# A change to a kernel

A Trainium2 kernel in raw Bass. Each change is traced through the code before it is run; then its result is given, and at the end why.

## The inputs

From the reference program:

~~~python
kernel_name = 'mk_vit_tower_postln_d1_tok_img1024_r4_00a1e9'
~~~

The reference program's inputs, by name, type and shape:

~~~text
x: float32 [8, 3, 256, 256]
L0_tok_scharr: float32 [2, 1, 3, 3]
L0_attn_A_log: float32 [64]
L0_attn_D: float32 [256]
L0_attn_C_re: float32 [256, 64]
L0_attn_C_im: float32 [256, 64]
L0_attn_log_dt: float32 [256]
L0_ffn_Wr1: float32 [256, 64]
L0_ffn_br1: float32 [64]
L0_ffn_Wr2: float32 [64, 8]
L0_ffn_br2: float32 [8]
L0_ffn_Ws1: float32 [256, 1024]
L0_ffn_bs1: float32 [1024]
L0_ffn_Ws2: float32 [1024, 256]
L0_ffn_bs2: float32 [256]
L0_ffn_We1: float32 [8, 256, 1024]
L0_ffn_be1: float32 [8, 1024]
L0_ffn_We2: float32 [8, 1024, 256]
L0_ffn_be2: float32 [8, 256]
~~~

## The kernel

This version passes the check below. Parts that the changes do not touch are left out, as marked.

~~~python
from contextlib import ExitStack
import concourse.bass as bass
import numpy as np
from concourse import mybir
F32 = mybir.dt.float32
F32R = mybir.dt.float32r
I32 = mybir.dt.int32
U32 = mybir.dt.uint32
ALU = mybir.AluOpType
ACT = mybir.ActivationFunctionType
X = mybir.AxisListType.X
P = 128
B, COLORS, L, M = 8, 3, 256, 256
LH = L // P
TILES = B * LH
PAIRS = B // 2
W2 = 2 * M
N_STATE = 64
MP = M // 2
Q = 32
NB = L // Q
GRAY = (0.2989, 0.587, 0.114)
EPS = 1e-5
TOKENS = B * L
E, K_TOP = 8, 2
I, IC = 1024, 8
PAIRS1 = IC // 2
R1 = M // 4
T = 256
SHARED = TOKENS // T
FIRST = 5
SLOTS = K_TOP * TOKENS // T + E - 1
LAST = FIRST + SLOTS
UNITS = SHARED + SLOTS
assert SLOTS % 2 == 1 and FIRST % 2 == 1 and FIRST < SHARED
SMALL = 9 * P + E * E + K_TOP * TILES + SLOTS * T // P
XM = M + 1
PARAMS = (("log_dt", MP), ("A_log", 1), ("taps", 18), ("seam_taps", 2), ("C_re", 2 * N_STATE))
XS_ROWS = (SLOTS + 1) * T
ZPARTS = 12
SOFT, GAP = 4, 21
def shape_constants():
    pos, freq = np.arange(P)[:, None], np.arange(P)[None, :]
    def waves(n, k):
        ang = np.pi * (n * (2 * k + 1) % (4 * P)) / (2 * P)
        return [np.cos(ang), -np.sin(ang)]
# ... lines 47 to 49 left out
    row, col = pos, freq
    bands = [(row - col == dy - 1) for dy in range(3)]
    ramp = np.broadcast_to(col, (P, P))
    seam = np.zeros((P, 2, P))
    seam[0:3, 0, P - 1] = 1
    seam[3:6, 1, 0] = 1
    upto = np.broadcast_to((np.arange(E)[None, :] <= np.arange(E)[:, None]).reshape(1, -1), (P, E * E))
    place = SLOTS * T + np.arange(K_TOP)[None, :, None] * TOKENS + np.arange(TILES) * P + pos[:, :, None]
    small = np.concatenate([np.stack(bands + [row == col, ramp], 1).reshape(P, -1), seam.reshape(P, -1),
                            row < col, np.ones((P, P)), upto, place.reshape(P, -1),
                            np.arange(SLOTS * T // P) * P + pos], 1)
    return np.ascontiguousarray(dft.reshape(P, -1), np.float32), np.ascontiguousarray(small, np.float32)
def front(nc, A, keep):
    xT, scratch = keep["xT"], keep["scratch"]
    hln = keep["hrow"][:, :, 0:M]
    small, eps_t, bank, wr1, br1 = keep["small"], keep["eps"], keep["bank"], keep["wr1"], keep["br1"]
    BAND = [small[:, i * P:(i + 1) * P] for i in range(3)]
    IDENT = small[:, 3 * P:4 * P]
    RAMP = small[:, 4 * P:5 * P]
    SEAM = [small[0:6, (5 + i) * P:(6 + i) * P] for i in range(2)]
    with ExitStack() as ctx:
        def sb(name, shape, dt=F32):
            return ctx.enter_context(nc.sbuf_tensor(name, shape, dt))
        def sem(name):
            return ctx.enter_context(nc.semaphore(name))
        NX = 3
        image = sb("image", [P, NX, COLORS, LH, M])
        gray = sb("gray", [P, LH, B, M + 2])
        edge_rows = sb("edge_rows", [6, B, M])
        dft = sb("dft", [P, 6, P])
        params = sb("params", [P, sum(n for _, n in PARAMS)])
        param, at = {}, 0
        for name, n in PARAMS:
            param[name] = params[:, at:at + n]
            at += n
        taps = param["taps"].rearrange("p (f y x) -> p f y x", f=2, y=3)
        seam_taps = param["seam_taps"][0:6]
        stencil = sb("stencil", [P, 2, 3, P])
        seam = sb("seam", [6, 2, 2, P])
        half_abs = sb("half_abs", [P, 2, 2, W2])
        h = sb("h", [P, LH, PAIRS, W2])
        log_dt, a_log = param["log_dt"], param["A_log"]
        a_exp = sb("a_exp", [P, 1])
        dt_exp = sb("dt_exp", [P, MP])
# ... lines 94 to 100 left out
        prod = sb("prod", [P, 3, 2, 2, W2])
# ... lines 102 to 105 left out
        sd = sb("sd", [P, TILES])
        rstd = sb("rstd", [P, TILES])
        shift = sb("shift0", [P, TILES])
        decay = keep["hrow"][:].rearrange("p t m -> p (t m)")[:, 0:MP * Q].rearrange("p (m q) -> p m q", q=Q)
        c_decay = scratch[:].rearrange("p (m h b) -> p m h b", h=2, b=NB)
        kq = xT[0:Q, 0, :].rearrange("q (b m) -> q b m", b=NB)
        r1T = scratch[0:R1, :]
        s_image = [sem(f"s_image{i}") for i in range(NX)]
        s_const, s_param, s_late = sem("s_const"), sem("s_param"), sem("s_late")
        s_pad = sem("s_pad")
        s_gray1 = sem("s_gray1")
        s_gray2 = sem("s_gray2")
        s_gray = sem("s_gray")
        s_rows = [sem(f"s_rows{i}") for i in range(PAIRS)]
        s_st0, s_stencil = sem("s_st0"), sem("s_stencil")
        s_edge = sem("s_edge")
        s_abs, s_h = sem("s_abs"), sem("s_h")
        s_exp0, s_dta, s_farg, s_far = sem("s_exp0"), sem("s_dta"), sem("s_farg"), sem("s_far")
# ... lines 124 to 135 left out
        EDGE = [bank[0], bank[1]]
        YB = [bank[2], bank[3]]
        XT = [YB] + 3 * [EDGE]
        HID = [bank[4], bank[5], bank[6], bank[4]]
        LOGITS = keep["logits"]
        KFB = YB
        SPECTRA = keep["psum"][:, 4:8, :]
        KSUM = [bank[4 + i] for i in range(4)]
        block = ctx.enter_context(nc.Block())
        @block.sync
        def _(sp):
            x = A["x"]
            def load_image(b):
                if b >= NX:
                    sp.wait_ge(s_gray, b - NX + 1)
                sp.dma_start(image[:, b % NX], x[b].rearrange("c (q p) m -> p (c q) m", p=P)
                             ).then_inc(s_image[b % NX], 16)
            def seam_rows(g):
                sp.wait_ge(s_pad, 2)
                sp.wait_ge(s_gray, 2 * g + 2)
                for k, (p, lh) in enumerate(((0, 1), (P - 1, 0))):
                    for dx in range(3):
                        sp.dma_start(edge_rows[3 * k + dx:3 * k + dx + 1, 2 * g:2 * g + 2, :],
                                     gray[p:p + 1, lh, 2 * g:2 * g + 2, dx:dx + M]).then_inc(s_rows[g], 16)
            sp.dma_start(small[:, 0:7 * P], A["small_table"][:, 0:7 * P]).then_inc(s_const, 16)
            for b in range(NX):
                load_image(b)
            seam_rows(0)
            load_image(3)
            load_image(4)
            seam_rows(1)
            load_image(5)
            sp.dma_start(keep["raw1"][:], A["W1"][E].rearrange("(c p) i -> p c i", p=P)).then_inc(keep["s_raw1"], 16)
            sp.dma_start(keep["raw2"][:], A["W2"][E].rearrange("(a p) c -> p a c", p=P)).then_inc(keep["s_raw2"], 16)
            load_image(6)
            seam_rows(2)
            load_image(7)
            seam_rows(3)
            n = zero.shape[1]
            sp.wait_ge(s_pad, 4)
            for i in range(ZPARTS):
                sp.dma_start(A["xs_d"].rearrange("(p r) c -> p (r c)", p=P)[:, i * n:(i + 1) * n], zero[:]
                             ).then_inc(keep["s_zero"], 16)
            sp.wait_ge(keep["s_zero"], ZPARTS * 16)
        @block.gpsimd
        def _(pool):
            pool.memset(gray[:, :, :, 0:1], 0.0).then_inc(s_pad, 1)
            pool.memset(gray[:, :, :, M + 1:M + 2], 0.0).then_inc(s_pad, 1)
            pool.memset(c_decay, 0.0).then_inc(s_cz, 1)
            pool.memset(eps_t[:], EPS).then_inc(s_pad, 1)
            pool.memset(zero[:], 0.0).then_inc(s_pad, 1)
            def sum_filters(n):
                g, lh = n // 2, n % 2
                pool.wait_ge(s_abs, 2 * n + 2)
                pool.tensor_tensor(h[:, lh, g, :], half_abs[:, lh, 0, :], half_abs[:, lh, 1, :],
                                   ALU.add).then_inc(s_h, 1)
            def sum_products(g, ks):
                spec = specs[g % 2]
                for k in ks:
                    pool.wait_ge(s_prod, 6 * g + 2 * k + 2)
                    if g == 1 and k == 0:
                        pool.wait_ge(s_gray, B)
                    if g >= 2 and k == 0:
                        pool.wait_ge(s_y, LH * (g - 1))
                    pool.tensor_tensor(spec[:, k, 0, :], prod[:, k, 0, 0, :], prod[:, k, 0, 1, :],
                                       ALU.subtract).then_inc(s_diff, 1)
                    pool.tensor_tensor(spec[:, k, 1, :], prod[:, k, 1, 0, :], prod[:, k, 1, 1, :],
                                       ALU.add).then_inc(s_diff, 1)
                    if k == 2:
                        pool.wait_ge(s_diff, 6 * g + 6)
                        pool.tensor_tensor(spec[:, 2], spec[:, 1], spec[:, 2], ALU.add).then_inc(s_spec, 1)
            for n in range(4):
                sum_filters(n)
            sum_products(0, (0, 1, 2))
            sum_filters(4)
            sum_products(1, (0, 1))
            sum_filters(5)
            sum_products(1, (2,))
            sum_products(2, (0,))
            sum_filters(6)
            sum_products(2, (1, 2))
            sum_filters(7)
            sum_products(3, (0, 1, 2))
        @block.scalar
        def _(act):
            act.dma_start(params[:], A["params"]).then_inc(s_param, 16)
            act.dma_start(small[:, 7 * P:], A["small_table"][:, 7 * P:]).then_inc(s_late, 16)
            act.dma_start(d_row[:], A["D"].rearrange("(a m) -> a m", a=1)).then_inc(s_late, 16)
            act.dma_start(dft[:].rearrange("p a b -> p (a b)"), A["dft_table"]).then_inc(s_late, 16)
            def gray_first(b):
                act.wait_ge(s_image[b % NX], 16 * (b // NX + 1))
                act.activation(gray[:, :, b, 1:M + 1], image[:, b % NX, 0], ACT.Copy,
                               scale=GRAY[0]).then_inc(s_gray1, 1)
            def abs_edges(n):
                for f in range(2):
                    act.wait_ge(s_edge, 2 * n + f + 1)
                    if n >= 2:
                        act.wait_ge(s_h, n - 1)
                    act.activation(half_abs[:, n % 2, f, :], EDGE[f], ACT.Abs, scale=0.5).then_inc(s_abs, 1)
            def deviation(g):
                act.wait_ge(s_mv, 4 * g + 4)
                act.activation(sd[:, 4 * g:4 * g + 4], mv[:, 4 * g:4 * g + 4, 1], ACT.Sqrt,
                               bias=eps_t[:, 0:1]).then_inc(s_sd, 1)
# ... lines 239 to 246 left out
            def copy_xt(g):
                for c in range(2):
                    act.wait_ge(s_xt, 2 * g + c + 1)
                    act.activation(xT[:, c, g * W2:(g + 1) * W2], XT[g][c], ACT.Copy).then_inc(s_xtc, 1)
            def relu(g):
                act.wait_ge(s_r1, g + 1)
                act.activation(r1T[:, g * W2:(g + 1) * W2], HID[g][0:R1, :], ACT.Relu,
                               bias=br1[:, 0:1]).then_inc(keep["s_relu"], 1)
            act.wait_ge(s_param, 16)
            gray_first(0)
            gray_first(1)
            act.activation(a_exp[:], a_log, ACT.Exp).then_inc(s_exp0, 1)
            act.activation(dt_exp[:], log_dt, ACT.Exp).then_inc(s_exp0, 1)
            act.wait_ge(s_farg, 1)
            act.activation(far[:], far[:], ACT.Exp, scale=float(Q)).then_inc(s_far, 1)
            for c in range(2):
                act.wait_ge(s_arg, c + 1)
                part = decay[:, c * MP // 2:(c + 1) * MP // 2, :]
                act.activation(part, part, ACT.Exp).then_inc(s_decay, 1)
            act.dma_start(wr1[:], A["Wr1"].rearrange("(c p) r -> p c r", p=P)).then_inc(s_early, 16)
            act.dma_start(br1[:], A["br1"].rearrange("(r a) -> r a", a=1)).then_inc(s_early, 16)
# ... lines 268 to 270 left out
            act.dma_start(keep["b2_rows"][:].rearrange("p e m -> p (e m)"),
                          A["b2"].rearrange("e m -> (e m)").partition_broadcast(P)).then_inc(s_early, 16)
            gray_first(2)
            abs_edges(0)
            abs_edges(1)
            gray_first(3)
            for i in range(4):
                act.wait_ge(s_ksum, i + 1)
                n = MP // 4
                act.activation(kq.rearrange("q b (h m) -> q m h b", h=2)[:, i * n:(i + 1) * n],
                               KSUM[i][0:Q, :].rearrange("q (m h b) -> q m h b", h=2, b=NB), ACT.Copy).then_inc(s_kq, 1)
            act.wait_ge(s_kq, 4)
            for i in range(P // Q):
                act.dma_start(taps_k[Q * i:Q * i + Q, :, :], kq[:, i::P // Q, :]).then_inc(s_relay, 16)
            gray_first(4)
            abs_edges(2)
            gray_first(5)
            abs_edges(3)
            for k in range(2):
                act.wait_ge(s_kf, k + 1)
                act.activation(kf[:, k, 0:2, :].rearrange("p a m -> p (a m)"), KFB[k], ACT.Copy).then_inc(s_kfc, 1)
                act.activation(kf[:, k, 2, :], KFB[k][:, 0:M], ACT.Copy).then_inc(s_kfc, 1)
            gray_first(6)
            abs_edges(4)
            gray_first(7)
            abs_edges(5)
            act.wait_ge(s_pad, 3)
            deviation(0)
            normalise(0)
# ... lines 300 to 317 left out
        def _(pe):
            def edges(n):
                g, lh = n // 2, n % 2
                if lh == 0:
                    pe.wait_ge(s_gray, 2 * g + 2)
                for f in range(2):
                    if n:
                        pe.wait_ge(s_abs, 2 * n - 1 + f)
                    for dx in range(3):
                        pe.matmul(EDGE[f], stencil[:, f, dx, :], gray[:, lh, 2 * g:2 * g + 2, dx:dx + M],
                                  start=(dx == 0), stop=False)
                pe.wait_ge(s_rows[g], 16 * 6)
                for f in range(2):
                    pe.matmul(EDGE[f], seam[:, f, lh, :], edge_rows[:, 2 * g:2 * g + 2, :],
                              start=False, stop=True).then_inc(s_edge, 1)
            def spectra(g):
                for j in range(2):
                    pe.wait_ge(s_h, 2 * g + j + 1)
                    if g:
                        pe.wait_ge(s_prod, 6 * (g - 1) + (4 if j == 0 else 6))
                    for ri in range(2):
                        mm = pe.matmul(SPECTRA[:, 2 * j + ri, :], dft[:, ri, :], h[:, j, g, :], start=True, stop=True)
                    mm.then_inc(s_u, 1)
# ... lines 341 to 376 left out
            def logits(g):
# ... lines 378 to 381 left out
                mm.then_inc(keep["s_logit"], 1)
            pe.wait_ge(s_const, 16)
            pe.wait_ge(s_param, 16)
            pe.transpose(bank[2][:, 0:P], c_in, IDENT).then_inc(s_ct, 1)
            pe.wait_ge(s_stencil, 6 + 4)
            pe.wait_ge(s_pad, 2)
            edges(0)
            edges(1)
# ... lines 390 to 400 left out
            pe.wait_ge(s_kd, 1)
            pe.wait_ge(s_late, 48)
            for ri in range(2):
                mm = pe.matmul(KFB[0][:, ri * M:(ri + 1) * M], dft[:, ri, :], taps_k[:, 0, :], start=True, stop=True)
# ... lines 405 to 434 left out
        def _(dve):
            dve.wait_ge(s_param, 16)
            dve.wait_ge(s_const, 16)
            for dy in range(3):
                if dy:
                    dve.wait_ge(s_st0, 6 * dy)
                for f in range(2):
                    for dx in range(3):
                        tap = taps[:, f, dy, dx:dx + 1]
                        if dy == 0:
                            st = dve.tensor_scalar(stencil[:, f, dx, :], BAND[0], tap, None, ALU.mult)
                        else:
                            st = dve.scalar_tensor_tensor(stencil[:, f, dx, :], BAND[dy], tap,
                                                          stencil[:, f, dx, :], ALU.mult, ALU.add)
                        st.then_inc(s_st0 if dy < 2 else s_stencil, 1)
            for f in range(2):
                for lh in range(LH):
                    dve.tensor_scalar(seam[:, f, lh, :], SEAM[lh], seam_taps[:, f:f + 1], None,
                                      ALU.mult).then_inc(s_stencil, 1)
            def gray_rest(b):
                dve.wait_ge(s_gray1, b + 1)
                for c in (1, 2):
                    if c == 2:
                        dve.wait_ge(s_gray2, b + 1)
                    dve.scalar_tensor_tensor(gray[:, :, b, 1:M + 1], image[:, b % NX, c], GRAY[c],
                                             gray[:, :, b, 1:M + 1], ALU.mult, ALU.add
                                             ).then_inc(s_gray2 if c == 1 else s_gray, 1)
            gray_rest(0)
            gray_rest(1)
            dve.wait_ge(s_exp0, 2)
            dve.tensor_scalar(neg_dta[:], dt_exp[:], a_exp[:, 0:1], -1.0, ALU.mult, ALU.mult).then_inc(s_dta, 1)
            dve.wait_ge(s_dta, 1)
            dve.tensor_tensor(far[:], neg_dta[:].unsqueeze(2).broadcast_to([P, MP, NB]),
                              RAMP[:, 0:NB].unsqueeze(1).broadcast_to([P, MP, NB]), ALU.mult).then_inc(s_farg, 1)
            for c in range(2):
                part = slice(c * MP // 2, (c + 1) * MP // 2)
                dve.tensor_tensor(decay[:, part, :], neg_dta[:, part].unsqueeze(2).broadcast_to([P, MP // 2, Q]),
                                  RAMP[:, 0:Q].unsqueeze(1).broadcast_to([P, MP // 2, Q]), ALU.mult).then_inc(s_arg, 1)
            dve.wait_ge(s_ct, 1)
            dve.wait_ge(s_cz, 1)
            dve.wait_ge(s_far, 1)
            for mh in range(2):
                r = slice(64 * mh, 64 * mh + 64)
                dve.tensor_tensor(c_decay[r, :, mh, :], bank[2][r, 0:P].unsqueeze(2).broadcast_to([64, MP, NB]),
                                  far[r], ALU.mult).then_inc(s_cd, 1)
            for b in range(2, 6):
                gray_rest(b)
            dve.wait_ge(s_relay, 16 * P // Q)
            dve.scalar_tensor_tensor(taps_k[0:1, 0], d_row[:], 1.0, taps_k[0:1, 0], ALU.add, ALU.add
                                     ).then_inc(s_kd, 1)
            def products(g):
                for n, (k, j) in enumerate(((0, 0), (1, 0), (0, 1))):
                    dve.wait_ge(s_u, 2 * g + j + 1)
                    if g:
                        dve.wait_ge(s_diff, 6 * (g - 1) + 2 * n + 2)
                    for kind in range(2):
                        dve.tensor_tensor(prod[:, n, kind].rearrange("p r (b m) -> p r b m", b=2),
                                          SPECTRA[:, 2 * j:2 * j + 2, :].rearrange("p r (b m) -> p r b m", b=2),
                                          kf[:, k, kind:kind + 2, :].unsqueeze(2).broadcast_to([P, 2, 2, M]),
                                          ALU.mult).then_inc(s_prod, 1)
            def moments(g):
                for lh in range(LH):
                    dve.wait_ge(s_y, LH * g + lh + 1)
                    for b in range(2):
                        t = 4 * g + 2 * b + lh
                        dve.bn_stats(stats[:, t, :], YB[lh][:, b * M:(b + 1) * M]).then_inc(s_stat, 1)
                dve.wait_ge(s_stat, 4 * g + 4)
                for t in range(4 * g, 4 * g + 4):
                    dve.bn_aggr(mv[:, t, :], stats[:, t, :]).then_inc(s_mv, 1)
            def scale(g):
                ts = slice(4 * g, 4 * g + 4)
                dve.wait_ge(s_sd, g + 1)
                dve.reciprocal(rstd[:, ts], sd[:, ts]).then_inc(s_rstd, 1)
                dve.wait_ge(s_rstd, g + 1)
                dve.scalar_tensor_tensor(shift[:, ts], mv[:, ts, 0], -1.0, rstd[:, ts], ALU.mult, ALU.mult
                                         ).then_inc(s_shift, 1)
            dve.wait_ge(s_kfc, 4)
            products(0)
            gray_rest(6)
            products(1)
            gray_rest(7)
            moments(0)
            scale(0)
            products(2)
# ... lines 519 to 525 left out
def experts(nc, A, keep, out):
    hrow, xT, small, eps_t, bank = (keep[k] for k in ("hrow", "xT", "small", "eps", "bank"))
    hln = hrow[:, :, 0:M]
    raw1, raw2, s_raw1, s_raw2 = (keep[k] for k in ("raw1", "raw2", "s_raw1", "s_raw2"))
    br2, b1_in, b2_rows = (keep[k] for k in ("br2", "b1_in", "b2_rows"))
    RAMP, BEFORE, ONES = small[:, 4 * P:5 * P], small[:, 7 * P:8 * P], small[:, 8 * P:9 * P]
    IDENT = small[:, 3 * P:4 * P]
    UPTO = small[:, 9 * P:9 * P + E * E].rearrange("p (e f) -> p e f", f=E)
    END = 9 * P + E * E + K_TOP * TILES
    PLACE = small[:, 9 * P + E * E:END].rearrange("p (k t) -> p k t", k=K_TOP)
    EMPTY = small[:, END:].rearrange("p (s j) -> p s j", s=SLOTS)
    with ExitStack() as ctx:
        def sb(name, shape, dt=F32):
            return ctx.enter_context(nc.sbuf_tensor(name, shape, dt))
        def sem(name):
            return ctx.enter_context(nc.semaphore(name))
# ... lines 542 to 554 left out
        acc = sb("acc", [P, TILES, M])
        def rt(name, shape=(P, TILES, E), dt=F32):
            return sb(name, list(shape), dt)
        logit, eq, key, rank = rt("logit"), rt("eq"), rt("key"), rt("rank")
# ... lines 559 to 561 left out
        col, col2 = rt("col", (P, TILES)), rt("col2", (P, TILES))
# ... lines 563 to 566 left out
        pos = rt("pos", (P, 2, TILES), I32)
# ... lines 568 to 589 left out
        s_rows = [sem(f"s_rows2_{i}") for i in range(len(rows))]
# ... lines 591 to 597 left out
        XB, RB = bank[6], bank[7]
        xs_d, ys_d = A["xs_d"], A["ys_d"]
        BATCHES = ((0, 8), (8, 16))
        STORES = ((0, 8), (8, 12), (12, 16))
        block = ctx.enter_context(nc.Block())
        MIX = 6
        @block.sync
        def _(sp):
            def load_w1(v, e):
                sp.wait_ge(s_w1l, v)
                sp.dma_start(raw1[:], A["W1"][e].rearrange("(c p) i -> p c i", p=P)).then_inc(s_raw1, 16)
            def load_w2(v, e):
                sp.wait_ge(s_w2l, v)
                sp.dma_start(raw2[:], A["W2"][e].rearrange("(a p) c -> p a c", p=P)).then_inc(s_raw2, 16)
            def load_x(s, par, first=False):
                if not first:
                    sp.wait_ge(s_place, s - 1)
                sp.dma_start(xs[:, par], xs_d[bass.ds(s * T, T), :].rearrange("(j p) c -> p j c", p=P)
                             ).then_inc(s_xs[par], 16)
            def expert_of(s):
                return sp.value_load(slot_e[0:1, bass.ds(s, 1)], min_val=0, max_val=E - 1)
            def slot(s, par, static=True):
                if static and s + 1 == SLOTS:
                    load_w1(s + 2, E)
                else:
                    load_w1(s + 2, expert_of(s + 1))
                    load_x(s + 1, 1 - par, first=static and s == 0)
                load_w2(s + 1, expert_of(s))
            sp.wait_ge(s_pos, 1)
            load_w1(1, expert_of(0))
            for i in range(2):
                sp.wait_ge(s_scat[i], 16 * K_TOP * TILES // 2)
            load_x(0, 0, first=True)
            slot(0, 0)
            slot(1, 1)
            with sp.Fori(2, SLOTS - 2, 2) as s:
                slot(s, 0, static=False)
                slot(s + 1, 1, static=False)
            slot(SLOTS - 1, 0)
            load_w2(SLOTS + 1, E)
            sp.wait_ge(s_w1l, SLOTS + 2)
            sp.wait_ge(s_w2l, SLOTS + 2)
            for par in range(2):
                sp.wait_ge(s_sent[par], 32 * ((SLOTS + 1 - par) // 2))
            for b in range(B):
                n = b % len(rows)
                if b >= len(rows):
                    sp.wait_ge(s_mix, 4 * (b - len(rows) + 1))
                    assert b - len(rows) < MIX
                for k in range(K_TOP):
                    r0 = SLOTS * T + k * TOKENS + b * L
                    sp.dma_start(rows[n][:, 2 * k:2 * k + 2, :], ys_d[r0:r0 + L, :].rearrange("(j p) c -> p j c", p=P)
                                 ).then_inc(s_rows[n], 16)
            for n, (t0, t1) in enumerate(STORES):
                if n + 1 < len(STORES):
                    sp.wait_ge(s_fin, n + 1)
                else:
                    sp.wait_ge(s_fin_last, 1)
                sp.dma_start(out[t0 // 2:t1 // 2].rearrange("b (h p) m -> p (b h) m", p=P), acc[:, t0:t1, :]
                             ).then_inc(s_out, 16)
            sp.wait_ge(s_out, 16 * len(STORES))
        @block.gpsimd
        def _(pool):
            for t in range(0, TILES, 4):
                pool.tensor_tensor(acc[:, t:t + 4, :], hln[:, t:t + 4, :],
                                   b2_rows[:, E:E + 1, :].broadcast_to([P, 4, M]), ALU.add).then_inc(s_acc0, 1)
            pool.tensor_copy(hrow[:, :, M], PLACE[:, 0, :]).then_inc(s_own, 1)
            pool.wait_ge(s_own, 1)
            pool.wait_ge(s_pos, 1)
            for k in range(K_TOP):
                for i in range(2):
                    ts = range(i * TILES // 2, (i + 1) * TILES // 2)
                    if k:
                        pool.wait_ge(s_scat[i], 16 * len(ts))
                        pool.tensor_copy(hrow[:, ts[0]:ts[-1] + 1, M], PLACE[:, 1, ts[0]:ts[-1] + 1]).then_inc(s_own, 1)
                        pool.wait_ge(s_own, i + 2)
                    for t in ts:
                        pool.indirect_dma_start(xs_d, bass.IndirectOffsetOnAxis(ap=pos[:, k, t:t + 1].bitcast(U32), axis=0),
                                                hrow[:, t, :], None).then_inc(s_scat[i], 16)
            def lo(u, par, pairs):
                for j in pairs:
                    pool.wait_ge(s_hhi, PAIRS1 * u + j + 1)
                    pool.tensor_tensor(h1_lo[:, par, 2 * j:2 * j + 2, :], h1[:, 2 * j:2 * j + 2, :],
                                       h1_hi[:, par, 2 * j:2 * j + 2, :].bitcast(F32), ALU.subtract).then_inc(s_hlo, 1)
            def send(s, par):
                for j in range(2):
                    pool.indirect_dma_start(ys_d, bass.IndirectOffsetOnAxis(ap=place_now[:, par, j:j + 1].bitcast(U32), axis=0),
                                            y[:, par, j, :], None).then_inc(s_sent[par], 16)
            lo(FIRST, 1, range(PAIRS1))
            lo(FIRST + 1, 0, range(PAIRS1))
            def slot(s, par):
                lo(FIRST + s, 1 - par, (0,))
                pool.wait_ge(s_y, FIRST + s - 1)
                lo(FIRST + s, 1 - par, (1,))
                send(s - 2, par)
                lo(FIRST + s, 1 - par, (2, 3))
            with pool.Fori(2, SLOTS - 2, 2) as s:
                slot(s, 0)
                slot(s + 1, 1)
            slot(SLOTS - 1, 0)
            pool.wait_ge(s_y, LAST - 1)
            send(SLOTS - 2, 1)
            pool.wait_ge(s_y, LAST)
            send(SLOTS - 1, 0)
            for b in range(MIX, B):
                pool.wait_ge(s_rows[b % len(rows)], 32 * (b // len(rows) + 1))
                now, both_tiles = rows[b % len(rows)], slice(2 * b, 2 * b + 2)
                for k in range(K_TOP):
                    part = now[:, 2 * k:2 * k + 2, :]
                    pool.tensor_tensor(part, part, gate_w[:, k, both_tiles].unsqueeze(2).broadcast_to([P, 2, M]),
                                       ALU.mult).then_inc(s_weighed, 1)
                for k in range(K_TOP):
                    pool.wait_ge(s_weighed, 2 * (b - MIX) + k + 1)
                    if k:
                        pool.wait_ge(s_mix2, 2 * (b - MIX) + 1)
                    pool.tensor_tensor(acc[:, both_tiles, :], acc[:, both_tiles, :], now[:, 2 * k:2 * k + 2, :],
                                       ALU.add).then_inc(s_mix2, 1)
        @block.scalar
        def _(act):
            def w1h(v, par, first=False):
                act.wait_ge(s_raw1, 16 * v + 16)
                if not first:
                    act.wait_ge(s_g1, PAIRS1 * (v + FIRST - 2))
                act.activation(w1_hi[:, par], raw1[:], ACT.Copy).then_inc(s_w1h, 1)
            def w2h(v, par, first=False):
                act.wait_ge(s_raw2, 16 * v + 16)
                if not first:
                    act.wait_ge(s_g2, v + FIRST - 2)
                act.activation(w2_hi[:, par], raw2[:], ACT.Copy).then_inc(s_w2h, 1)
            def xh(u, par, group=None, first=False):
                if not first:
                    act.wait_ge(s_g1, PAIRS1 * (u - 1))
# ... lines 730 to 799 left out
            def deviation(n):
                t0, t1 = BATCHES[n]
                act.wait_ge(s_mv, t1)
                act.activation(sd[:, t0:t1], mv[:, t0:t1, 1], ACT.Sqrt, bias=eps_t[:, 0:1]).then_inc(s_sd, 1)
# ... lines 804 to 885 left out
        def _(dve):
            done = [0]
            def step(ins):
                done[0] += 1
                ins.then_inc(s_ro, 1)
                dve.wait_ge(s_ro, done[0])
            def w1l(v, par):
                dve.wait_ge(s_w1h, v + 1)
                dve.tensor_tensor(w1_lo[:, par], raw1[:], w1_hi[:, par].bitcast(F32), ALU.subtract).then_inc(s_w1l, 1)
            def w2l(v, par):
                dve.wait_ge(s_w2h, v + 1)
                dve.tensor_tensor(w2_lo[:, par], raw2[:], w2_hi[:, par].bitcast(F32), ALU.subtract).then_inc(s_w2l, 1)
            def xl(u, par, group=None):
                dve.wait_ge(s_xh, u + 1)
                src = XB.rearrange("p (c t) -> p c t", c=2) if group is None else xT[:, :, group * T:(group + 1) * T]
                dve.tensor_tensor(x_lo[:, par], src, x_hi[:, par].bitcast(F32), ALU.subtract).then_inc(s_xl, 1)
            def h1l(u, par, pairs):
                for j in pairs:
                    dve.wait_ge(s_hhi, PAIRS1 * u + j + 1)
                    dve.tensor_tensor(h1_lo[:, par, 2 * j:2 * j + 2, :], h1[:, 2 * j:2 * j + 2, :],
                                      h1_hi[:, par, 2 * j:2 * j + 2, :].bitcast(F32), ALU.subtract).then_inc(s_hlo, 1)
            def h1h(u, par, pairs):
                dve.wait_ge(s_g2, u - 1)
# ... lines 909 to 911 left out
            def y_shared(u, group):
                dve.wait_ge(s_g2, u + 1)
                dve.tensor_tensor(acc[:, 2 * group:2 * group + 2, :], G2[u % 2].rearrange("p (j c) -> p j c", j=2),
                                  acc[:, 2 * group:2 * group + 2, :], ALU.add).then_inc(s_y, 1)
            def y_slot(s, par, first=False):
                dve.wait_ge(s_g2, FIRST + s + 1)
                if not first:
# ... lines 919 to 921 left out
                dve.tensor_tensor(y[:, par], G2[1 - par].rearrange("p (j c) -> p j c", j=2),
                                  b2_rows[:, bass.ds(e, 1), :].broadcast_to([P, 2, M]), ALU.add).then_inc(s_y, 1)
            def place(s, par):
                dve.tensor_tensor(places[:, bass.ds(s, 1), :], xs[:, par, :, M].unsqueeze(1),
                                  EMPTY[:, bass.ds(s, 1), :], ALU.max).then_inc(s_place, 1)
            def slot(s, par, static=True):
                if static and s < 2:
# ... lines 929 to 937 left out
                w2l(s + 1, 1 - par)
            def over(ap, n):
                return ap.unsqueeze(2).broadcast_to([P, TILES, n])
            def tiles_of(ap):
                return ap.unsqueeze(1).broadcast_to([P, TILES, E])
            xl(0, 0, 0)
# ... lines 944 to 1014 left out
            def moments(t0, t1):
                for t in range(t0, t1):
                    dve.bn_stats(stats[:, t, :], acc[:, t, :]).then_inc(s_st, 1)
                for t in range(t0, t1):
                    dve.wait_ge(s_st, t + 1)
                    dve.bn_aggr(mv[:, t, :], stats[:, t, :]).then_inc(s_mv, 1)
            def mix(b, ks=(0, 1)):
                dve.wait_ge(s_rows[b % len(rows)], 32 * (b // len(rows) + 1))
                for k in ks:
                    if k:
                        dve.wait_ge(s_mix, 4 * b + 2)
                    for j in range(2):
                        t = 2 * b + j
                        dve.scalar_tensor_tensor(acc[:, t, :], rows[b % len(rows)][:, 2 * k + j, :],
                                                 gate_w[:, k, t:t + 1], acc[:, t, :], ALU.mult, ALU.add
                                                 ).then_inc(s_mix, 1)
            def scale(n):
                t0, t1 = BATCHES[n]
                dve.wait_ge(s_sd, n + 1)
                dve.reciprocal(rstd[:, t0:t1], sd[:, t0:t1]).then_inc(s_rstd, 1)
                dve.wait_ge(s_rstd, n + 1)
                dve.scalar_tensor_tensor(shift[:, t0:t1], mv[:, t0:t1, 0], -1.0, rstd[:, t0:t1], ALU.mult, ALU.mult
                                         ).then_inc(s_shift, 1)
# ... lines 1038 to 1074 left out
def build(nc, A, out):
    with ExitStack() as ctx:
        def sb(name, shape, dt=F32):
            return ctx.enter_context(nc.sbuf_tensor(name, shape, dt))
        keep = {"hrow": sb("hrow", [P, TILES, XM]), "xT": sb("xT", [P, 2, TOKENS]),
                "small": sb("small", [P, SMALL]), "eps": sb("eps", [P, 1]),
                "raw1": sb("raw1", [P, 2, I]), "raw2": sb("raw2", [P, IC, M]),
                "scratch": sb("scratch", [P, TOKENS]), "wr1": sb("wr1", [P, 2, R1]), "br1": sb("br1", [R1, 1]),
                "wr2": sb("wr2", [R1, E]), "br2": sb("br2", [P, E]), "b1_in": sb("b1_in", [(E + 1) * IC, P]),
                "b2_rows": sb("b2_rows", [P, E + 1, M])}
        keep["psum"] = ctx.enter_context(nc.psum_tensor("psum", [P, 8, 512], F32))[:]
        keep["logits"] = keep["psum"][:, 7, 0:TILES * E]
        keep["bank"] = [keep["psum"][:, i, :] for i in range(8)]
        for n in ("s_raw1", "s_raw2", "s_zero", "s_early", "s_relu", "s_logit"):
            keep[n] = ctx.enter_context(nc.semaphore(n))
        front(nc, A, keep)
        experts(nc, A, keep, out)
def pack_params(given):
    taps = given["scharr"][:, 0]
    seam = np.concatenate([taps[:, 2].T, taps[:, 0].T])
    parts = {
        "log_dt": np.repeat(given["log_dt"].reshape(2, MP), N_STATE, 0),
        "A_log": np.tile(given["A_log"], 2)[:, None],
        "taps": np.broadcast_to(taps.reshape(1, -1), (P, 18)),
        "seam_taps": np.resize(seam, (P, 2)),
        "C_re": given["C_re"].reshape(2, MP, N_STATE).transpose(1, 0, 2).reshape(P, -1),
    }
    return np.concatenate([parts[n] for n, _ in PARAMS], 1)
def kernel(**inputs):
# ... lines 1104 to 1107 left out
    dft, small = shape_constants()
# ... lines 1109 to 1114 left out
    arrays, A = {}, {}
    for n, a in tables.items():
        arrays[f"in_{n}_dram"] = np.ascontiguousarray(a)
        A[n] = nc.dram_tensor(f"in_{n}_dram", a.shape, mybir.dt.from_np(a.dtype), kind="ExternalInput").ap()
    for n, rows, cols in (("xs_d", XS_ROWS, XM), ("ys_d", SLOTS * T + K_TOP * TOKENS, M)):
        A[n] = nc.dram_tensor(n, (rows, cols), F32, kind="Internal").ap()
    out = nc.dram_tensor("out_dram", (B, L, M), F32, kind="ExternalOutput").ap()
# ... lines 1122 to 1125 left out
~~~

## The check

Each version is built for the chip and then run in the instruction-level simulator with its race detector on. The run must end, and the outputs must be finite and agree with the reference within bounds. A version can fail by a data race, a semaphore race, a deadlock, NaN or inf, wrong values, a read of memory that it has not written, or a refusal by the build. The simulator fills memory that was never written with NaN and refuses most reads of bytes that still belong to an earlier tile. The race detector takes semaphore waits and drains, with what follows from them, as order. Queue order serves between TensorE's matmuls and transposes, except in the row-tile case below; on another engine it does not order a compute instruction's write after an earlier compute instruction's read, whatever the distance. It also counts as data races, when nothing orders them, two engines on one PSUM bank and 32-partition quadrant, reads included; two matmuls from different row tiles of one tiling mode into one bank and quadrant; and two Pool instructions in which different Q7 cores both read or both write the same 16 partitions, the cores being counted from each operand's start partition. A wait on an engine's compute instruction covers its earlier compute instructions. Most reads of SBUF or PSUM bytes last written under another tensor's name are refused, padding included.

## Change 1, to the kernel above

~~~diff
--- before.py
+++ after.py
@@ -33,7 +33,8 @@
 LAST = FIRST + SLOTS
 UNITS = SHARED + SLOTS
 assert SLOTS % 2 == 1 and FIRST % 2 == 1 and FIRST < SHARED
-SMALL = 9 * P + E * E + K_TOP * TILES + SLOTS * T // P
+EARLY = 7 * P + 2
+SMALL = EARLY + 2 * P + E * E + K_TOP * TILES + SLOTS * T // P
 XM = M + 1
 PARAMS = (("log_dt", MP), ("A_log", 1), ("taps", 18), ("seam_taps", 2), ("C_re", 2 * N_STATE))
 XS_ROWS = (SLOTS + 1) * T
@@ -51,12 +52,13 @@
     bands = [(row - col == dy - 1) for dy in range(3)]
     ramp = np.broadcast_to(col, (P, P))
     seam = np.zeros((P, 2, P))
-    seam[0:3, 0, P - 1] = 1
-    seam[3:6, 1, 0] = 1
+    seam[0:9, 0, P - 1] = 1
+    seam[9:18, 1, 0] = 1
+    is_lo = pos // 3 % 3 == 2
     upto = np.broadcast_to((np.arange(E)[None, :] <= np.arange(E)[:, None]).reshape(1, -1), (P, E * E))
     place = SLOTS * T + np.arange(K_TOP)[None, :, None] * TOKENS + np.arange(TILES) * P + pos[:, :, None]
     small = np.concatenate([np.stack(bands + [row == col, ramp], 1).reshape(P, -1), seam.reshape(P, -1),
-                            row < col, np.ones((P, P)), upto, place.reshape(P, -1),
+                            1 - is_lo, is_lo, row < col, np.ones((P, P)), upto, place.reshape(P, -1),
                             np.arange(SLOTS * T // P) * P + pos], 1)
     return np.ascontiguousarray(dft.reshape(P, -1), np.float32), np.ascontiguousarray(small, np.float32)
 def front(nc, A, keep):
@@ -66,7 +68,8 @@
     BAND = [small[:, i * P:(i + 1) * P] for i in range(3)]
     IDENT = small[:, 3 * P:4 * P]
     RAMP = small[:, 4 * P:5 * P]
-    SEAM = [small[0:6, (5 + i) * P:(6 + i) * P] for i in range(2)]
+    SEAM = [small[0:18, (5 + i) * P:(6 + i) * P] for i in range(2)]
+    IS_HI, IS_LO = small[0:18, EARLY - 2:EARLY - 1], small[0:18, EARLY - 1:EARLY]
     with ExitStack() as ctx:
         def sb(name, shape, dt=F32):
             return ctx.enter_context(nc.sbuf_tensor(name, shape, dt))
@@ -74,8 +77,8 @@
             return ctx.enter_context(nc.semaphore(name))
         NX = 3
         image = sb("image", [P, NX, COLORS, LH, M])
-        gray = sb("gray", [P, LH, B, M + 2])
-        edge_rows = sb("edge_rows", [6, B, M])
+        gray = sb("gray", [P, 2, LH, 4, M + 2], F32R)
+        edge_rows = sb("edge_rows", [18, 2, 2, M + 2], F32R)
         dft = sb("dft", [P, 6, P])
         params = sb("params", [P, sum(n for _, n in PARAMS)])
         param, at = {}, 0
@@ -83,9 +86,10 @@
             param[name] = params[:, at:at + n]
             at += n
         taps = param["taps"].rearrange("p (f y x) -> p f y x", f=2, y=3)
-        seam_taps = param["seam_taps"][0:6]
-        stencil = sb("stencil", [P, 2, 3, P])
-        seam = sb("seam", [6, 2, 2, P])
+        seam_taps = param["seam_taps"][0:18]
+        stencil = sb("stencil", [P, 2, 2, 3, P], F32R)
+        seam = sb("seam", [18, 2, 2, P], F32R)
+        seam_split = sb("seam_split", [18, 3, 2])
         half_abs = sb("half_abs", [P, 2, 2, W2])
         h = sb("h", [P, LH, PAIRS, W2])
         log_dt, a_log = param["log_dt"], param["A_log"]
@@ -106,6 +110,8 @@
         sd = sb("sd", [P, TILES])
         rstd = sb("rstd", [P, TILES])
         shift = sb("shift0", [P, TILES])
+        stencil_parts = prod[:].rearrange("p a b c w -> p (a b c w)")[:, 0:18 * P].rearrange(
+            "p (y f x l) -> p y f x l", y=3, f=2, x=3)
         decay = keep["hrow"][:].rearrange("p t m -> p (t m)")[:, 0:MP * Q].rearrange("p (m q) -> p m q", q=Q)
         c_decay = scratch[:].rearrange("p (m h b) -> p m h b", h=2, b=NB)
         kq = xT[0:Q, 0, :].rearrange("q (b m) -> q b m", b=NB)
@@ -116,6 +122,8 @@
         s_gray1 = sem("s_gray1")
         s_gray2 = sem("s_gray2")
         s_gray = sem("s_gray")
+        s_ghi, s_glo = sem("s_ghi"), sem("s_glo")
+        s_sth, s_seam = sem("s_sth"), sem("s_seam")
         s_rows = [sem(f"s_rows{i}") for i in range(PAIRS)]
         s_st0, s_stencil = sem("s_st0"), sem("s_stencil")
         s_edge = sem("s_edge")
@@ -147,17 +155,23 @@
             x = A["x"]
             def load_image(b):
                 if b >= NX:
-                    sp.wait_ge(s_gray, b - NX + 1)
+                    sp.wait_ge(s_glo, b - NX + 1)
                 sp.dma_start(image[:, b % NX], x[b].rearrange("c (q p) m -> p (c q) m", p=P)
                              ).then_inc(s_image[b % NX], 16)
             def seam_rows(g):
                 sp.wait_ge(s_pad, 2)
-                sp.wait_ge(s_gray, 2 * g + 2)
+                sp.wait_ge(s_glo, 2 * g + 2)
+                if g >= 2:
+                    sp.wait_ge(s_edge, 4 * g - 4)
+                n = 2 * (M + 2) - 2
                 for k, (p, lh) in enumerate(((0, 1), (P - 1, 0))):
-                    for dx in range(3):
-                        sp.dma_start(edge_rows[3 * k + dx:3 * k + dx + 1, 2 * g:2 * g + 2, :],
-                                     gray[p:p + 1, lh, 2 * g:2 * g + 2, dx:dx + M]).then_inc(s_rows[g], 16)
-            sp.dma_start(small[:, 0:7 * P], A["small_table"][:, 0:7 * P]).then_inc(s_const, 16)
+                    for e, part in enumerate((0, 1, 0)):
+                        row = gray[p:p + 1, part, lh, 2 * (g % 2), :].bitcast(F32)
+                        windows = bass.AP(row.tensor, row.offset, [list(row.ap[0]), [1, 3], [1, n]])
+                        r = 9 * k + 3 * e
+                        to = edge_rows[r:r + 3, g % 2].rearrange("r b m -> r (b m)")[:, 0:n].bitcast(F32)
+                        sp.dma_start(to, windows).then_inc(s_rows[g], 16)
+            sp.dma_start(small[:, 0:EARLY], A["small_table"][:, 0:EARLY]).then_inc(s_const, 16)
             for b in range(NX):
                 load_image(b)
             seam_rows(0)
@@ -179,8 +193,9 @@
             sp.wait_ge(keep["s_zero"], ZPARTS * 16)
         @block.gpsimd
         def _(pool):
-            pool.memset(gray[:, :, :, 0:1], 0.0).then_inc(s_pad, 1)
-            pool.memset(gray[:, :, :, M + 1:M + 2], 0.0).then_inc(s_pad, 1)
+            pads = gray[:].rearrange("p a h b m -> p (a h b) m")
+            pool.memset(pads[:, :, 0:1], 0.0).then_inc(s_pad, 1)
+            pool.memset(pads[:, :, M + 1:M + 2], 0.0).then_inc(s_pad, 1)
             pool.memset(c_decay, 0.0).then_inc(s_cz, 1)
             pool.memset(eps_t[:], EPS).then_inc(s_pad, 1)
             pool.memset(zero[:], 0.0).then_inc(s_pad, 1)
@@ -194,7 +209,7 @@
                 for k in ks:
                     pool.wait_ge(s_prod, 6 * g + 2 * k + 2)
                     if g == 1 and k == 0:
-                        pool.wait_ge(s_gray, B)
+                        pool.wait_ge(s_glo, B)
                     if g >= 2 and k == 0:
                         pool.wait_ge(s_y, LH * (g - 1))
                     pool.tensor_tensor(spec[:, k, 0, :], prod[:, k, 0, 0, :], prod[:, k, 0, 1, :],
@@ -219,13 +234,17 @@
         @block.scalar
         def _(act):
             act.dma_start(params[:], A["params"]).then_inc(s_param, 16)
-            act.dma_start(small[:, 7 * P:], A["small_table"][:, 7 * P:]).then_inc(s_late, 16)
+            act.dma_start(small[:, EARLY:], A["small_table"][:, EARLY:]).then_inc(s_late, 16)
             act.dma_start(d_row[:], A["D"].rearrange("(a m) -> a m", a=1)).then_inc(s_late, 16)
             act.dma_start(dft[:].rearrange("p a b -> p (a b)"), A["dft_table"]).then_inc(s_late, 16)
             def gray_first(b):
                 act.wait_ge(s_image[b % NX], 16 * (b // NX + 1))
-                act.activation(gray[:, :, b, 1:M + 1], image[:, b % NX, 0], ACT.Copy,
-                               scale=GRAY[0]).then_inc(s_gray1, 1)
+                act.activation(image[:, b % NX, 0], image[:, b % NX, 0], ACT.Copy, scale=GRAY[0]).then_inc(s_gray1, 1)
+            def gray_hi(b):
+                act.wait_ge(s_gray, b + 1)
+                if b >= 4:
+                    act.wait_ge(s_edge, 4 * (b // 2) - 4)
+                act.activation(gray[:, 0, :, b % 4, 1:M + 1], image[:, b % NX, 0], ACT.Copy).then_inc(s_ghi, 1)
             def abs_edges(n):
                 for f in range(2):
                     act.wait_ge(s_edge, 2 * n + f + 1)
@@ -253,10 +272,15 @@
                 act.activation(r1T[:, g * W2:(g + 1) * W2], HID[g][0:R1, :], ACT.Relu,
                                bias=br1[:, 0:1]).then_inc(keep["s_relu"], 1)
             act.wait_ge(s_param, 16)
+            act.activation(a_exp[:], a_log, ACT.Exp).then_inc(s_exp0, 1)
+            act.activation(dt_exp[:], log_dt, ACT.Exp).then_inc(s_exp0, 1)
+            act.activation(seam_split[:, 0, :].bitcast(F32R), seam_taps, ACT.Copy).then_inc(s_seam, 1)
             gray_first(0)
             gray_first(1)
-            act.activation(a_exp[:], a_log, ACT.Exp).then_inc(s_exp0, 1)
-            act.activation(dt_exp[:], log_dt, ACT.Exp).then_inc(s_exp0, 1)
+            act.wait_ge(s_st0, 5)
+            act.activation(stencil[:, 0], stencil_parts[:, 0], ACT.Copy).then_inc(s_sth, 1)
+            gray_hi(0)
+            gray_hi(1)
             act.wait_ge(s_farg, 1)
             act.activation(far[:], far[:], ACT.Exp, scale=float(Q)).then_inc(s_far, 1)
             for c in range(2):
@@ -271,9 +295,11 @@
             act.dma_start(keep["b2_rows"][:].rearrange("p e m -> p (e m)"),
                           A["b2"].rearrange("e m -> (e m)").partition_broadcast(P)).then_inc(s_early, 16)
             gray_first(2)
+            gray_first(3)
             abs_edges(0)
+            gray_hi(2)
+            gray_hi(3)
             abs_edges(1)
-            gray_first(3)
             for i in range(4):
                 act.wait_ge(s_ksum, i + 1)
                 n = MP // 4
@@ -283,16 +309,20 @@
             for i in range(P // Q):
                 act.dma_start(taps_k[Q * i:Q * i + Q, :, :], kq[:, i::P // Q, :]).then_inc(s_relay, 16)
             gray_first(4)
+            gray_first(5)
             abs_edges(2)
-            gray_first(5)
+            gray_hi(4)
+            gray_hi(5)
             abs_edges(3)
             for k in range(2):
                 act.wait_ge(s_kf, k + 1)
                 act.activation(kf[:, k, 0:2, :].rearrange("p a m -> p (a m)"), KFB[k], ACT.Copy).then_inc(s_kfc, 1)
                 act.activation(kf[:, k, 2, :], KFB[k][:, 0:M], ACT.Copy).then_inc(s_kfc, 1)
             gray_first(6)
+            gray_first(7)
             abs_edges(4)
-            gray_first(7)
+            gray_hi(6)
+            gray_hi(7)
             abs_edges(5)
             act.wait_ge(s_pad, 3)
             deviation(0)
@@ -319,16 +349,18 @@
             def edges(n):
                 g, lh = n // 2, n % 2
                 if lh == 0:
-                    pe.wait_ge(s_gray, 2 * g + 2)
+                    pe.wait_ge(s_glo, 2 * g + 2)
+                b = 2 * (g % 2)
                 for f in range(2):
                     if n:
                         pe.wait_ge(s_abs, 2 * n - 1 + f)
-                    for dx in range(3):
-                        pe.matmul(EDGE[f], stencil[:, f, dx, :], gray[:, lh, 2 * g:2 * g + 2, dx:dx + M],
-                                  start=(dx == 0), stop=False)
+                    for st, x in ((0, 0), (0, 1), (1, 0)):
+                        for dx in range(3):
+                            pe.matmul(EDGE[f], stencil[:, st, f, dx, :], gray[:, x, lh, b:b + 2, dx:dx + M],
+                                      start=(st + x + dx == 0), stop=False)
                 pe.wait_ge(s_rows[g], 16 * 6)
                 for f in range(2):
-                    pe.matmul(EDGE[f], seam[:, f, lh, :], edge_rows[:, 2 * g:2 * g + 2, :],
+                    pe.matmul(EDGE[f], seam[:, f, lh, :], edge_rows[:, g % 2, :, 0:M],
                               start=False, stop=True).then_inc(s_edge, 1)
             def spectra(g):
                 for j in range(2):
@@ -383,7 +415,7 @@
             pe.wait_ge(s_const, 16)
             pe.wait_ge(s_param, 16)
             pe.transpose(bank[2][:, 0:P], c_in, IDENT).then_inc(s_ct, 1)
-            pe.wait_ge(s_stencil, 6 + 4)
+            pe.wait_ge(s_stencil, 1 + 4)
             pe.wait_ge(s_pad, 2)
             edges(0)
             edges(1)
@@ -436,31 +468,42 @@
             dve.wait_ge(s_param, 16)
             dve.wait_ge(s_const, 16)
             for dy in range(3):
-                if dy:
-                    dve.wait_ge(s_st0, 6 * dy)
-                for f in range(2):
-                    for dx in range(3):
-                        tap = taps[:, f, dy, dx:dx + 1]
-                        if dy == 0:
-                            st = dve.tensor_scalar(stencil[:, f, dx, :], BAND[0], tap, None, ALU.mult)
-                        else:
-                            st = dve.scalar_tensor_tensor(stencil[:, f, dx, :], BAND[dy], tap,
-                                                          stencil[:, f, dx, :], ALU.mult, ALU.add)
-                        st.then_inc(s_st0 if dy < 2 else s_stencil, 1)
+                dve.tensor_tensor(stencil_parts[:, dy], BAND[dy].unsqueeze(1).unsqueeze(1).broadcast_to([P, 2, 3, P]),
+                                  taps[:, :, dy, :].unsqueeze(3).broadcast_to([P, 2, 3, P]), ALU.mult).then_inc(s_st0, 1)
+            for dy in (1, 2):
+                dve.wait_ge(s_st0, 2 + dy)
+                dve.tensor_tensor(stencil_parts[:, 0], stencil_parts[:, 0], stencil_parts[:, dy], ALU.add).then_inc(s_st0, 1)
+            dve.wait_ge(s_seam, 1)
+            dve.tensor_tensor(seam_split[:, 1, :], seam_taps, seam_split[:, 0, :], ALU.subtract).then_inc(s_seam, 1)
+            dve.wait_ge(s_seam, 2)
+            dve.tensor_scalar(seam_split[:, 2, :], seam_split[:, 0, :], IS_HI, None, ALU.mult).then_inc(s_seam, 1)
+            dve.wait_ge(s_seam, 3)
+            dve.scalar_tensor_tensor(seam_split[:, 2, :], seam_split[:, 1, :], IS_LO, seam_split[:, 2, :],
+                                     ALU.mult, ALU.add).then_inc(s_seam, 1)
+            dve.wait_ge(s_seam, 4)
             for f in range(2):
                 for lh in range(LH):
-                    dve.tensor_scalar(seam[:, f, lh, :], SEAM[lh], seam_taps[:, f:f + 1], None,
+                    dve.tensor_scalar(seam[:, f, lh, :], SEAM[lh], seam_split[:, 2, f:f + 1], None,
                                       ALU.mult).then_inc(s_stencil, 1)
             def gray_rest(b):
                 dve.wait_ge(s_gray1, b + 1)
+                gray0 = image[:, b % NX, 0]
                 for c in (1, 2):
                     if c == 2:
                         dve.wait_ge(s_gray2, b + 1)
-                    dve.scalar_tensor_tensor(gray[:, :, b, 1:M + 1], image[:, b % NX, c], GRAY[c],
-                                             gray[:, :, b, 1:M + 1], ALU.mult, ALU.add
+                    dve.scalar_tensor_tensor(gray0, image[:, b % NX, c], GRAY[c], gray0, ALU.mult, ALU.add
                                              ).then_inc(s_gray2 if c == 1 else s_gray, 1)
+            def gray_lo(b):
+                dve.wait_ge(s_ghi, b + 1)
+                dve.tensor_tensor(gray[:, 1, :, b % 4, 1:M + 1], image[:, b % NX, 0],
+                                  gray[:, 0, :, b % 4, 1:M + 1].bitcast(F32), ALU.subtract).then_inc(s_glo, 1)
             gray_rest(0)
             gray_rest(1)
+            dve.wait_ge(s_sth, 1)
+            dve.tensor_tensor(stencil[:, 1], stencil_parts[:, 0], stencil[:, 0].bitcast(F32), ALU.subtract
+                              ).then_inc(s_stencil, 1)
+            gray_lo(0)
+            gray_lo(1)
             dve.wait_ge(s_exp0, 2)
             dve.tensor_scalar(neg_dta[:], dt_exp[:], a_exp[:, 0:1], -1.0, ALU.mult, ALU.mult).then_inc(s_dta, 1)
             dve.wait_ge(s_dta, 1)
@@ -477,8 +520,11 @@
                 r = slice(64 * mh, 64 * mh + 64)
                 dve.tensor_tensor(c_decay[r, :, mh, :], bank[2][r, 0:P].unsqueeze(2).broadcast_to([64, MP, NB]),
                                   far[r], ALU.mult).then_inc(s_cd, 1)
-            for b in range(2, 6):
+            for b in (2, 4):
                 gray_rest(b)
+                gray_rest(b + 1)
+                gray_lo(b)
+                gray_lo(b + 1)
             dve.wait_ge(s_relay, 16 * P // Q)
             dve.scalar_tensor_tensor(taps_k[0:1, 0], d_row[:], 1.0, taps_k[0:1, 0], ALU.add, ALU.add
                                      ).then_inc(s_kd, 1)
@@ -511,8 +557,10 @@
             dve.wait_ge(s_kfc, 4)
             products(0)
             gray_rest(6)
+            gray_rest(7)
+            gray_lo(6)
+            gray_lo(7)
             products(1)
-            gray_rest(7)
             moments(0)
             scale(0)
             products(2)
@@ -528,12 +576,12 @@
     hln = hrow[:, :, 0:M]
     raw1, raw2, s_raw1, s_raw2 = (keep[k] for k in ("raw1", "raw2", "s_raw1", "s_raw2"))
     br2, b1_in, b2_rows = (keep[k] for k in ("br2", "b1_in", "b2_rows"))
-    RAMP, BEFORE, ONES = small[:, 4 * P:5 * P], small[:, 7 * P:8 * P], small[:, 8 * P:9 * P]
+    RAMP, BEFORE, ONES = small[:, 4 * P:5 * P], small[:, EARLY:EARLY + P], small[:, EARLY + P:EARLY + 2 * P]
     IDENT = small[:, 3 * P:4 * P]
-    UPTO = small[:, 9 * P:9 * P + E * E].rearrange("p (e f) -> p e f", f=E)
-    END = 9 * P + E * E + K_TOP * TILES
-    PLACE = small[:, 9 * P + E * E:END].rearrange("p (k t) -> p k t", k=K_TOP)
-    EMPTY = small[:, END:].rearrange("p (s j) -> p s j", s=SLOTS)
+    END = EARLY + 2 * P + E * E
+    UPTO = small[:, END - E * E:END].rearrange("p (e f) -> p e f", f=E)
+    PLACE = small[:, END:END + K_TOP * TILES].rearrange("p (k t) -> p k t", k=K_TOP)
+    EMPTY = small[:, END + K_TOP * TILES:].rearrange("p (s j) -> p s j", s=SLOTS)
     with ExitStack() as ctx:
         def sb(name, shape, dt=F32):
             return ctx.enter_context(nc.sbuf_tensor(name, shape, dt))
@@ -1091,7 +1139,7 @@
         experts(nc, A, keep, out)
 def pack_params(given):
     taps = given["scharr"][:, 0]
-    seam = np.concatenate([taps[:, 2].T, taps[:, 0].T])
+    seam = np.concatenate([np.tile(taps[:, dy].T, (3, 1)) for dy in (2, 0)])
     parts = {
         "log_dt": np.repeat(given["log_dt"].reshape(2, MP), N_STATE, 0),
         "A_log": np.tile(given["A_log"], 2)[:, None],
~~~

### Trace

1. Hunks in the diff's order.
   - Constants: `EARLY = 7P+2` and `SMALL` grow by two columns. The table's seam rows go from 3+3 to 9+9, and `is_lo` columns are added.
   - Buffers: `gray` becomes F32R `[P,2,LH,4,M+2]` (hi/lo, ring of four images). `edge_rows` becomes F32R `[18,2,2,M+2]`. `stencil`, `seam` become F32R, `seam_split` is new, and `stencil_parts` is a view of `prod`.
   - Semaphores: `s_ghi`, `s_glo`, `s_sth`, `s_seam` are new.
   - SP: image loads and `seam_rows` wait on `s_glo`; row DMAs use three-window sources.
   - Pool: pad memsets on a rearranged view; a wait on `s_glo` 8.
   - ACT: gray is summed in place in `image`; `gray_hi` is added; the order changes.
   - PE: nine band matmuls per filter, then the seam matmul; `s_stencil` 5.
   - DVE: new stencil build, seam split, `gray_lo`, new order.
   - Experts: slices of `small`. Host: tiled seam taps.

2. Table layout. The columns are 5P + 2P + 1 + 1 = 898 = `EARLY`, then P, P, 64, places and empties. `BEFORE`, `ONES`, `UPTO = [END-E*E:END]`, `PLACE` and `EMPTY` follow that order, and the two DMAs split at `EARLY`. `IS_HI` and `IS_LO` lie in the first DMA, for which DVE waits `s_const` 16. Indices agree.

3. Space per partition: `gray` was 2·8·258·4 = 16512 bytes and remains 2·2·4·258·4 = 16512. `edge_rows` goes 8192 to 4128, `stencil` 3072 to 6144, `seam` stays 2048, `seam_split` adds 24 and `small` 8. The net is a decrease.

4. Stencil. Do the parts exist before they are summed? Three products take `s_st0` to 3. The sums wait 3 and 4 and leave 5. ACT waits 5, rounds into `stencil[:,0]` and raises `s_sth`; DVE waits 1 and writes the residue. Operands have three free dimensions, `[P,2,3,P]`, with 18·128 = 2304 elements inside `prod`'s 6144. Does `products(0)` overwrite `prod` too early? DVE queue order would not settle it, but the residue raises `s_stencil`, PE waits `1 + 4`, PE later produces the `s_kf` results, ACT copies them, and DVE waits `s_kfc` 4. The chain orders it.

5. Seam taps. ACT writes part 0 (`s_seam` 1), DVE writes part 1 (2), then part 2 twice (3, 4), with a wait before each use. Rows are 9k+3e+dx: e=0 is hi data with hi tap, e=1 lo data with hi tap, e=2 hi data with lo tap. `pos // 3 % 3 == 2` selects e=2 for rows 6–8 and 15–17. Host tiling gives tap dx on each row, dy 2 for k=0 and dy 0 for k=1. Four seam increments plus one residue make exactly 5.

6. Row DMA. For `n = 514`, windows start at 0, 1, 2 and end at 513, 514, 515; two adjacent 258-element images end at 515, so no window leaves the pair. The AP steps partitions only in dim 0. Matmul reads columns 0–255 and 258–513, all below 514. Is the source `[1,3,514]` against destination `[3,514]` a new kind of mismatch? The unchanged image load already copies a three-dimensional AP into `image[:, b % NX]` of four dimensions; element counts are equal here, 1542. A float32r destination would be a cast, but `to` is bitcast to F32, so HWDGE sees a plain copy. Six DMAs give 96, PE's `16 * 6`.

7. Is everything in the window written? SP waits `s_pad` 2 and `s_glo` 2g+2. `gray_lo` waits `s_ghi`, so both halves of both images have landed, and the pads come from the two memsets over `(a h b)`. No NaN enters.

8. Ring reuse of `gray`. `gray_hi(4)` waits `s_edge` 4, which is after `edges(0)` and `edges(1)`; `gray_hi(6)` waits 8. Those matmuls also waited `s_rows`, so the DMA reads are over, and PE had waited `s_glo`, so DVE's reads of the old hi are over. `gray_lo` inherits this through `s_ghi`. `edge_rows` slot g%2 waits `4 * g - 4`: 4 for g=2, 8 for g=3. Ordered.

9. `image` reuse. `load_image(3)` waits `s_glo` 1, `load_image(7)` waits 5. That covers DVE's colour reads and, through `s_ghi`, ACT's hi read. The in-place sums are ordered by `s_gray1`, `s_gray2`, `s_gray`. Where `specs` live is left out; the Pool wait now demands `s_glo` 8, later than every image access.

10. Matmul flags. `start=(st + x + dx == 0)` is true only for the first of nine; the seam matmul ends the group. Both operands are F32R. The dropped product is lo×lo. N is 2·256 = 512, one bank.

11. Start-up order. DVE's seam step needs ACT's copy, which needs only `s_param`. ACT's `s_st0` wait needs only DVE's first five instructions. DVE's `gray_rest(0)` and `(1)` wait on `s_gray1`, and ACT issues both `gray_first` before its `s_st0` wait. Hi and lo for 0 and 1 follow, then the exponentials. No cycle.

12. Pair 1: ACT runs `gray_first(2)`, `(3)`, `abs_edges(0)`, then hi 2 and 3. Image 3 needs `s_glo` 2 through `seam_rows(0)`; `edges(0)` needs the same and `s_rows[0]`. DVE's lo 2 and 3 come after `c_decay`, before ACT's `KSUM` copies are needed. It closes.

13. Pair 2: DVE now needs `gray_lo(5)` before `s_relay` and `s_kd`; `gray_hi(4)` follows `abs_edges(2)`, so `edges(2)` must precede PE's `s_kd` wait. That PE line is left out. In the earlier code `gray_rest(5)` also preceded `s_kd`, and its `gray_first(5)` stood behind `abs_edges(2)`; since that version ends, `edges(2)` must already come first. `gray_hi(5)` stands before `abs_edges(3)`, so no further edge is demanded.

14. Pair 3: DVE places lo 6 and 7 before `products(1)`; they need `abs_edges(4)`, so `edges(4)`. Could PE need `products(1)` first? `spectra(1)` needs only `products(0)`. `spectra(2)` needs `s_h` 5, already behind `abs_edges(4)`. The second `sum_products` completes after `sum_filters(5)`, which is behind `edges(5)`. Image 7 needs `seam_rows(2)`: `s_glo` 6 and `s_edge` 4, both earlier. No printed cycle.

15. Operand rules. Pool memset into F32R, dx=1 starts of F32R moving data, and F32R data relayed as F32 bits remain: the Trainium skill requires element alignment, which 4-byte starts meet, and does not say more about float32r there. That is residual build risk.

16. Weighing: no fault is established. The riskiest access is the overlapping window DMA together with ring reuse; `sp.wait_ge(s_edge, 4 * g - 4)` and the `s_edge` wait in `gray_hi` close it. The forecast is a pass, with the float32r build rules and the reordered queues as the remaining doubt.

Verdict before the run: it passes the check (chance of passing: 79 in 100).

### Result

The version was refused by the build.

~~~text
AssertionError: memset: ap has dtype dt.float32r, which MEMSET cannot write (the compiler back end fails NEFF generation with NCC_IXCG864, an ISA check); memset a float32 bitcast of the access pattern instead, ap.bitcast(dt.float32), which fills it with the constant's float32 bits (a float32r matmul truncates the low 12 mantissa bits of whatever the tile holds)
  line 1170, in kernel: build(nc, A, out)
  line 1138, in build: front(nc, A, keep)
  line 194, in front: @block.gpsimd
  line 197, in _: pool.memset(pads[:, :, 0:1], 0.0).then_inc(s_pad, 1)
~~~

## Trying a fix

Step 15 named "Pool memset into F32R" as a residual build risk, and the message confirms it. The dtype float32r comes from `gray`, now declared F32R; `pads` inherits it, so both pad memsets, at columns 0 and M + 1, need a float32 bitcast. The remaining printed memsets are not on tensors the change made F32R.

~~~diff
--- before.py
+++ after.py
@@ -194,5 +194,5 @@
         @block.gpsimd
         def _(pool):
-            pads = gray[:].rearrange("p a h b m -> p (a h b) m")
+            pads = gray[:].rearrange("p a h b m -> p (a h b) m").bitcast(F32)
             pool.memset(pads[:, :, 0:1], 0.0).then_inc(s_pad, 1)
             pool.memset(pads[:, :, M + 1:M + 2], 0.0).then_inc(s_pad, 1)
~~~

One bitcast on the shared view makes both memsets float32 over the same bytes, and 0.0 has the same bits in either type, so no count or space total changes. The build stopped early in the Pool block, so the scalar, PE and DVE blocks of `front` are untested: float32r matmul operands, odd window starts and the reordered queues may still hide a second fault. A pass remains likelier than not. Chance of passing: 72 in 100.

The patched version passed the check.

The pass confirms that the float32 view serves both pad memsets, and that the float32r matmuls, window reads and reordered queues hold under the check; the patched version was not run on a chip. The patch cures the fault for the check. It adds no wait and gives up no part of the change: `gray` stays F32R and only the view that `pads` names is float32. No other printed memset needs mending.

## Why change 1 failed

MEMSET may not write a float32r access pattern. The rule comes from the build's message, which gives it as an ISA check of the compiler back end. A rearranged view keeps its tensor's dtype, and in the passing kernel `gray` had the default `dt=F32`, which protected both memsets. The bitcast changes no byte of the fill: the constant is 0.0, whose float32 bits are all zero, so truncating the low mantissa bits leaves the pads exact zeros.

On a chip. The build refuses this version, so no program exists and nothing reaches a chip.

The trace in hindsight. Step 15 went wrong. It named "Pool memset into F32R", then answered it with element alignment, which 4-byte starts meet. Alignment does not decide which dtypes an instruction can write, so the operand's legality was never tested; it was left as residual risk while the forecast stayed a pass. Step 7 used the two memsets as the writers of the pads without asking about their dtype.

The printed code gave only a hint. ACT and DVE write `gray`, `stencil` and `seam` as bare F32R, but the DMA operands and DVE's F32R reads take a float32 view, as in `row = gray[p:p + 1, part, lh, 2 * (g % 2), :].bitcast(F32)` and in DVE's subtract operands. The bare `pads` view was the only printed F32R destination filled with a constant. The exact MEMSET rule is stated only by the message.

The counts in steps 2, 3, 5 and 6 agree with the code: 898 columns, 16512 bytes for `gray`, five stencil increments, 1542 elements. The patched version passed with the other lines of the change as they stood.

To carry over. When a change turns a tensor's dtype into float32r, list every instruction that writes it and check the dtype each may write; a memset on its float32r access pattern is refused, a float32 bitcast of the access pattern cures that, and alignment says nothing about this.
